# A change to a kernel

A Trainium2 kernel in Tile for eight cores. Each change is traced through the code before it is run; then its result is given, and at the end why.

## The inputs

From the reference program:

~~~python
kernel_name = 'mk_flamingo_gated_d1_seqx_r4_2bcc33'
~~~

The reference program's inputs, by name, type and shape, before any split over the cores:

~~~text
x: bfloat16 [8, 256, 512]
ctx_2048: bfloat16 [8, 256, 512]
mask_Bx1x2048_fk1: bfloat16 [8, 1, 512]
g_xattn: bfloat16 [1]
g_ffn: bfloat16 [1]
L0_xattn_Wq: bfloat16 [256, 256]
L0_xattn_bq: bfloat16 [256]
L0_xattn_Wk: bfloat16 [256, 256]
L0_xattn_bk: bfloat16 [256]
L0_xattn_Wv: bfloat16 [256, 256]
L0_xattn_bv: bfloat16 [256]
L0_ffn_Wr: bfloat16 [32, 512]
L0_ffn_U: bfloat16 [32, 512, 16]
L0_ffn_V: bfloat16 [32, 16, 512]
L0_ffn_attr: bfloat16 [32, 32]
L0_ffn_Wa: bfloat16 [1, 32]
~~~

## The kernel

This version passes the check below.

~~~python
from concourse import bass, mybir
from concourse.libnrt import PhysicalAddress
from concourse.masks import make_identity
from concourse.replica_groups import get_dma_mask_from_physical
import concourse.tile as tile
F32 = mybir.dt.float32
BF16 = mybir.dt.bfloat16
ALU = mybir.AluOpType
ACTF = mybir.ActivationFunctionType
ET = mybir.EngineType
AX = mybir.AxisListType
R8 = ("core_a", "core_b", "hbm")
T = 512
EPS = 1e-5
def input_shard_spec():
    return {
        "x": (R8, None, None),
        "ctx_2048": (R8, None, None),
        "mask_Bx1x2048_fk1": (R8, None, None),
    }
def logical_to_phys(logical, node):
    for k in range(128):
        pa = PhysicalAddress.from_phys(k, node_id=node)
        if pa.to_logical() == logical:
            return pa
    raise AssertionError(logical)
def kernel(tc: tile.TileContext, ins: dict, outs: list) -> None:
    nc = tc.nc
    x_d, c_d, m_d = ins["x"], ins["ctx_2048"], ins["mask_Bx1x2048_fk1"]
    out = outs[0]
    V, G, S, P = nc.vector, nc.gpsimd, nc.scalar, nc.tensor
    FG = [(0, 64), (64, 128), (192, 64)]
    with (
        tc.sbuf_pool(name="const", bufs=1) as cp,
        tc.sbuf_pool(name="work", bufs=2) as wp,
        tc.sbuf_pool(name="epool", bufs=6) as ep,
        tc.psum_pool(name="ps_s", bufs=3) as ps_s,
        tc.psum_pool(name="ps_acc", bufs=1) as ps_acc,
        tc.psum_pool(name="ps_w", bufs=1) as ps_w,
    ):
        x_sb = cp.tile([128, 2, T], BF16, name="x_sb")
        ctx_sb = cp.tile([128, 2, T], BF16, name="ctx_sb")
        w_sb = cp.tile([128, 3, 2, 256], BF16, name="w_sb")
        nc.sync.dma_start(out=x_sb[:], in_=x_d[0].rearrange("(a p) t -> p a t", p=128))
        S.dma_start(out=w_sb[:, 0], in_=ins["L0_xattn_Wk"].rearrange("(a p) c -> p a c", p=128))
        nc.sync.dma_start(out=ctx_sb[:], in_=c_d[0].rearrange("(a p) t -> p a t", p=128))
        S.dma_start(out=w_sb[:, 1], in_=ins["L0_xattn_Wq"].rearrange("(a p) c -> p a c", p=128))
        S.preload_act_table_set("natural_log_exp_and_others")
        nc.sync.dma_start(out=w_sb[:, 2], in_=ins["L0_xattn_Wv"].rearrange("(a p) c -> p a c", p=128))
        ident = cp.tile([128, 128], BF16, name="ident")
        ones = cp.tile([128, 512], BF16, name="ones")
        bpad = cp.tile([1, 2, 16, 32], BF16, name="bpad")
        wT = cp.tile([128, 2, 2, 16, 32], BF16, name="wT")
        V.memset(ones[:], 1.0)
        G.affine_select(ident[:], ones[:, 0:128], [[-1, 128]], ALU.is_equal, 0.0, base=0, channel_multiplier=1)
        V.memset(bpad[:], 0.0)
        V.memset(bpad[:, 0, :, 16:17], 1.0)
        V.memset(bpad[:, 1, :, 17:18], 999424.0)
        V.memset(wT[:], 0.0)
        bv_row = cp.tile([1, 256], BF16, name="bv_row")
        msk = cp.tile([128, 4], BF16, name="msk")
        gg = cp.tile([128, 2], BF16, name="gg")
        for bi, nm in enumerate(("L0_xattn_bk", "L0_xattn_bq")):
            G.dma_start(out=bpad[:, bi, :, 0:16], in_=ins[nm].rearrange("(o h d) -> o h d", o=1, d=16))
        G.dma_start(out=msk[:], in_=m_d[0, 0].rearrange("(p c) -> p c", c=4))
        G.dma_start(out=bv_row[:], in_=ins["L0_xattn_bv"].rearrange("(o c) -> o c", o=1))
        G.dma_start(out=gg[:, 0:1], in_=ins["g_xattn"].rearrange("(o c) -> o c", o=1).broadcast_to([128, 1]))
        G.dma_start(out=gg[:, 1:2], in_=ins["g_ffn"].rearrange("(o c) -> o c", o=1).broadcast_to([128, 1]))
        wr_sb = cp.tile([32, T], BF16, name="wr_sb")
        nc.sync.dma_start(out=wr_sb[:], in_=ins["L0_ffn_Wr"][:, :])
        attr_sb = cp.tile([32, 32], BF16, name="attr_sb")
        nc.sync.dma_start(out=attr_sb[:], in_=ins["L0_ffn_attr"][:, :])
        wa_sb = cp.tile([32, 1], BF16, name="wa_sb")
        nc.sync.dma_start(out=wa_sb[:], in_=ins["L0_ffn_Wa"].rearrange("o a -> a o"))
        u_sb = cp.tile([128, 32, 64], BF16, name="u_sb")
        nc.sync.dma_start(out=u_sb[:], in_=ins["L0_ffn_U"].rearrange("s (p c) r -> p s (c r)", c=4))
        v_sb = cp.tile([128, 4, T], BF16, name="v_sb")
        for qq in range(4):
            nc.sync.dma_start(
                out=v_sb[32 * qq : 32 * qq + 32],
                in_=ins["L0_ffn_V"].rearrange("s (m q) h -> q s m h", q=4)[qq],
            )
        xg = []
        for g, (lo, n) in enumerate(FG):
            xt = cp.tile([n, T], BF16, name=f"xg{g}")
            nc.sync.dma_start(out=xt[:], in_=x_d[0, lo : lo + n, :])
            xg.append(xt)
        st = cp.tile([128, 2, V.BN_STATS_DIM], F32, name="st")
        mv = cp.tile([128, 2, 2], F32, name="mv")
        xn = cp.tile([128, 2, T], BF16, name="xn")
        rstd = cp.tile([128, 2], F32, name="rstd")
        eps_t = cp.tile([128, 1], F32, name="eps_t")
        V.memset(eps_t[:], EPS)
        wvT = cp.tile([128, 2, 256], BF16, name="wvT")
        bias = cp.tile([128, 8], F32, name="bias")
        kT = cp.tile([128, 4, T], BF16, name="kT")
        qT = cp.tile([128, 4, T], BF16, name="qT")
        vaug = cp.tile([128, 4, 16, 17], BF16, name="vaug")
        def w_half(wi, o, pool, tag, eng):
            pt = pool.tile([128, 2, 128], BF16, name="pt", tag=tag)
            for a in range(2):
                P.transpose(pt[:, a], w_sb[:, wi, o, a * 128 : (a + 1) * 128], ident[:])
            eng(wT[:, wi, :, 8 * o : 8 * o + 8, 0:16], pt[:].rearrange("p a (h d) -> p a h d", d=16))
        def project(i, which, pool, tag, act=False):
            src = ctx_sb if which == 0 else xn
            dst = kT if which == 0 else qT
            pp = pool.tile([128, T], F32, name="pp", tag=tag)
            for a in range(2):
                P.matmul(
                    pp[:],
                    wT[:, which, a].rearrange("p h d -> p (h d)")[:, i * 128 : (i + 1) * 128],
                    src[:, a],
                    start=a == 0,
                    stop=a == 1,
                )
            o = dst[:, i].rearrange("k (c p) -> k c p", c=4)
            r = pp[:].rearrange("k (p c) -> k c p", c=4)
            b = bias[:, 4 * which + i : 4 * which + i + 1]
            if act:
                S.activation(o, r, ACTF.Identity, bias=b)
            else:
                V.tensor_scalar(o, r, b, None, ALU.add)
        def v_weights(pool, tag):
            pt = pool.tile([128, 2, 256], BF16, name="ptv", tag=tag)
            for a in range(2):
                for o in range(2):
                    P.transpose(pt[:, a, o * 128 : (o + 1) * 128], w_sb[:, 2, o, a * 128 : (a + 1) * 128], ident[:])
            V.tensor_copy(wvT[:], pt[:])
        def project_v(c2, pool, tag):
            pp = pool.tile([128, 2, 256], F32, name="ppv", tag=tag)
            for cc_ in range(2):
                c = 2 * c2 + cc_
                for a in range(2):
                    P.matmul(
                        pp[:, cc_],
                        ctx_sb[:, a].rearrange("k (p c) -> k c p", c=4)[:, c],
                        wvT[:, a],
                        start=a == 0,
                        stop=False,
                    )
                P.matmul(pp[:, cc_], ones[0:1, 0:128], bv_row[:], start=False, stop=True)
            for cc_ in range(2):
                c = 2 * c2 + cc_
                V.tensor_scalar(
                    vaug[:, c, :, 0:16], pp[:, cc_].rearrange("p (h d) -> p h d", d=16), msk[:, c : c + 1], None, ALU.mult
                )
        tg = cp.tile([128, 2], F32, name="tg")
        tmg = cp.tile([128, 4], F32, name="tmg")
        def gates():
            S.activation(tg[:], gg[:], ACTF.Exp, scale=2.0)
            V.tensor_scalar(tg[:], tg[:], 1.0, None, ALU.add)
            V.reciprocal(tg[:], tg[:])
            V.tensor_scalar(tg[:], tg[:], -2.0, 1.0, ALU.mult, ALU.add)
            V.tensor_scalar(tmg[:], msk[:], tg[:, 0:1], None, ALU.mult)
        xc = cp.tile([128, 2, T], BF16, name="xc")
        xcT = cp.tile([128, 4, 256], BF16, name="xcT")
        wrT = cp.tile([128, 4, 33], BF16, name="wrT")
        uc = cp.tile([128, 4, T], BF16, name="uc")
        aw = cp.tile([128, 32], F32, name="aw")
        us = cp.tile([128, T], F32, name="us")
        usb = cp.tile([128, T], BF16, name="usb")
        def prep_x(a):
            G.tensor_scalar(xc[:, a], x_sb[:, a], mv[:, a, 0:1], None, ALU.subtract)
            pt = ps_w.tile([128, 4, 128], BF16, name="ptx", tag="w")
            for c in range(4):
                P.transpose(pt[:, c], xc[:, a].rearrange("k (p c) -> k c p", c=4)[:, c], ident[:])
            V.tensor_copy(xcT[:, :, a * 128 : (a + 1) * 128], pt[:])
        def prep_router():
            wm = cp.tile([32, 1], F32, name="wm")
            wrc = cp.tile([32, T], BF16, name="wrc")
            V.tensor_reduce(wm[:], wr_sb[:], AX.X, ALU.add)
            V.tensor_scalar(wm[:], wm[:], 1.0 / T, None, ALU.mult)
            V.tensor_scalar(wrc[:], wr_sb[:], wm[:], None, ALU.subtract)
            pt = ps_w.tile([128, 5, 32], BF16, name="ptr", tag="w")
            for c in range(4):
                P.transpose(pt[:, c], wrc[:].rearrange("k (p c) -> k c p", c=4)[:, c], ident[0:32, 0:32])
            P.transpose(pt[0:32, 4], attr_sb[:], ident[0:32, 0:32])
            V.tensor_copy(wrT[:, :, 0:32], pt[:, 0:4])
            V.memset(wrT[:, :, 32:33], 1.0)
            atT = cp.tile([32, 32], BF16, name="atT")
            V.tensor_copy(atT[:], pt[0:32, 4])
            war = cp.tile([32, 128], BF16, name="war")
            V.tensor_copy(war[:], wa_sb[:].broadcast_to([32, 128]))
            pz = ps_w.tile([128, 32], F32, name="pz", tag="w")
            P.matmul(pz[:], war[:], atT[:], start=True, stop=True)
            S.activation(aw[:], pz[:], ACTF.Exp, scale=-1.0)
            V.tensor_scalar(aw[:], aw[:], 1.0, None, ALU.add)
            V.reciprocal(aw[:], aw[:])
        def prep_u():
            pu = ps_w.tile([128, T], F32, name="pu", tag="w")
            for c in range(4):
                P.matmul(
                    pu[:], ones[:, 0:128], u_sb[:, :, c * 16 : (c + 1) * 16], start=c == 0, stop=c == 3
                )
            um = cp.tile([128, T], F32, name="um")
            V.tensor_scalar(um[:], pu[:], 1.0 / T, None, ALU.mult)
            for c in range(4):
                G.tensor_tensor(
                    uc[:, c].rearrange("p (r s) -> p s r", r=16),
                    u_sb[:, :, c * 16 : (c + 1) * 16],
                    um[:].rearrange("p (s r) -> p s r", r=16),
                    ALU.subtract,
                )
        at_t = [cp.tile([128, 4, n], BF16, name=f"at{g}") for g, (lo, n) in enumerate(FG)]
        x2_t = [cp.tile([128, 4, n], BF16, name=f"x2_{g}") for g, (lo, n) in enumerate(FG)]
        sq_t = [cp.tile([128, 4, n], BF16, name=f"sq{g}") for g, (lo, n) in enumerate(FG)]
        GRP = [(0, 0), (1, 0), (1, 64), (2, 0)]
        lands = [cp.tile([n, 8, T], BF16, name=f"land{g}") for g, (lo, n) in enumerate(FG)]
        with tc.collective(
            replica_groups=[list(range(8))], shared_outs=[l[:] for l in lands], sems=3
        ) as cc:
            es = {}
            accs = {}
            def burst(n):
                i, c = divmod(n, 4)
                for pair in range(2):
                    sp = ps_s.tile([128, 2, T], F32, name="sp", tag="sp")
                    for jj in range(2):
                        j = pair * 2 + jj
                        P.matmul(
                            sp[:, jj],
                            kT[32 * j : 32 * j + 32, i, c * 128 : (c + 1) * 128],
                            qT[32 * j : 32 * j + 32, i, :],
                            start=True,
                            stop=True,
                        )
                    e = ep.tile([128, 2, T], BF16, name="e")
                    S.activation(e[:], sp[:], ACTF.Exp, scale=0.25)
                    es[n, pair] = e
            def pv(n, pair):
                i, c = divmod(n, 4)
                first = c == 0 and pair == 0
                if first:
                    accs[i] = ps_acc.tile([128, T], F32, name="acc", tag="acc")
                av = accs[i][:, 0:272].rearrange("p (c h e) -> p c h e", c=4, h=4)
                e = es.pop((n, pair))
                for jj in range(2):
                    j = pair * 2 + jj
                    for tcn in range(4):
                        P.matmul(
                            av[:, tcn, j],
                            e[:, jj, tcn * 128 : (tcn + 1) * 128],
                            vaug[:, c, 4 * i + j],
                            start=first and jj == 0 and tcn == 0,
                            stop=pair == 1 and c == 3 and jj == 1 and tcn == 3,
                            skip_group_check=True,
                        )
            def normalise(i, last):
                g, off = GRP[i]
                av = accs[i][:, 0:272].rearrange("p (c h e) -> p c h e", c=4, h=4)
                at, x2, sq = (t[:, :, off : off + 64] for t in (at_t[g], x2_t[g], sq_t[g]))
                r = wp.tile([128, 4, 4], F32, name="r")
                V.tensor_scalar(r[:], av[:, :, :, 16], 1e-36, None, ALU.max)
                V.reciprocal(r[:], r[:])
                V.tensor_tensor(r[:], r[:], tmg[:].unsqueeze(2).broadcast_to([128, 4, 4]), ALU.mult)
                V.tensor_tensor(
                    at.rearrange("p c (h d) -> p c h d", d=16),
                    av[:, :, :, 0:16],
                    r[:].unsqueeze(3).broadcast_to([128, 4, 4, 16]),
                    ALU.mult,
                )
                E = V if last else G
                E.tensor_tensor(x2, at, xcT[:, :, 64 * i : 64 * i + 64], ALU.add)
                E.tensor_tensor(sq, x2, x2, ALU.mult)
            def ffn(g):
                lo, n = FG[g]
                last = g == 2
                at, x2, sq = at_t[g], x2_t[g], sq_t[g]
                def bank(shape, nm):
                    if last:
                        return ps_s.tile(shape, F32, name=nm, tag="sp")
                    return ps_w.tile(shape, F32, name=nm, tag="w")
                sc = bank([n, 40], "sc")
                for c in range(4):
                    P.matmul(sc[:, 0:33], x2[:, c], wrT[:, c], start=c == 0, stop=c == 3)
                for c in range(4):
                    P.matmul(sc[:, 33:34], sq[:, c], ones[:, 0:1], start=c == 0, stop=c == 3)
                scs = wp.tile([n, 34], F32, name=f"scs{g}")
                V.tensor_copy(scs[:], sc[:, 0:34])
                hu = bank([128, 4, n], "hu")
                for m in range(4):
                    for c in range(4):
                        P.matmul(hu[:, m], uc[:, c, m * 128 : (m + 1) * 128], x2[:, c], start=c == 0, stop=c == 3)
                hus = wp.tile([128, 4, n], BF16, name=f"hus{g}")
                mean = wp.tile([n, 1], F32, name=f"mean{g}")
                var = wp.tile([n, 1], F32, name=f"var{g}")
                rs = wp.tile([n, 1], F32, name=f"rs{g}")
                V.tensor_scalar(mean[:], scs[:, 32:33], 1.0 / T, None, ALU.mult)
                V.tensor_tensor(var[:], mean[:], mean[:], ALU.mult)
                V.scalar_tensor_tensor(var[:], scs[:, 33:34], 1.0 / T, var[:], ALU.mult, ALU.subtract)
                S.activation(rs[:], var[:], ACTF.Ln, bias=eps_t[0:n])
                S.activation(rs[:], rs[:], ACTF.Exp, scale=-0.5)
                m8 = wp.tile([n, 8], F32, name=f"m8{g}")
                V.max(m8[:], scs[:, 0:32])
                d = wp.tile([n, 32], F32, name=f"d{g}")
                V.tensor_scalar(d[:], scs[:, 0:32], m8[:, 0:1], None, ALU.subtract)
                V.tensor_copy(hus[:], hu[:])
                p = wp.tile([n, 32], F32, name=f"p{g}")
                z = wp.tile([n, 1], F32, name=f"z{g}")
                S.activation(p[:], d[:], ACTF.Exp, scale=rs[:], accum_out=z[:])
                mp = wp.tile([n, 4, 32], BF16, name=f"mp{g}")
                s2 = wp.tile([n, 1], F32, name=f"s2{g}")
                ga = wp.tile([n, 1], F32, name=f"ga{g}")
                junk = wp.tile([n, 32], F32, name=f"junk{g}")
                V.scalar_tensor_tensor(
                    mp[:],
                    scs[:, 0:32].unsqueeze(1).broadcast_to([n, 4, 32]),
                    m8[:, 1:2],
                    p[:].unsqueeze(1).broadcast_to([n, 4, 32]),
                    ALU.is_ge,
                    ALU.mult,
                    accum_out=s2[:],
                )
                yield
                xa = bank([n, T], "xa")
                for c in range(4):
                    P.matmul(xa[:, c * 128 : (c + 1) * 128], at[:, c], ident[:], start=True, stop=True)
                xs = wp.tile([n, T], F32, name=f"xs{g}")
                V.tensor_tensor(
                    xs[:].rearrange("k (p c) -> k c p", c=4),
                    xa[:].rearrange("k (c p) -> k c p", c=4),
                    xg[g][:].rearrange("k (p c) -> k c p", c=4),
                    ALU.add,
                )
                yield
                gx = bank([128, n], "gx")
                P.matmul(gx[:], mp[:].rearrange("k q s -> k (q s)"), ident[0:n, 0:n], start=True, stop=True)
                hg = wp.tile([128, 4, n], BF16, name=f"hg{g}")
                V.tensor_tensor(hg[:], gx[:].unsqueeze(1).broadcast_to([128, 4, n]), hus[:], ALU.mult)
                V.scalar_tensor_tensor(junk[:], mp[:, 0], 4.0, aw[0:n], ALU.mult, ALU.mult, accum_out=ga[:])
                rr = wp.tile([n, 1], F32, name=f"rr{g}")
                co = wp.tile([n, 1], F32, name=f"co{g}")
                V.scalar_tensor_tensor(rr[:], z[:], 4e-8, s2[:], ALU.mult, ALU.add)
                V.reciprocal(rr[:], rr[:])
                V.tensor_tensor(co[:], ga[:], rr[:], ALU.mult)
                V.tensor_scalar(co[:], co[:], 0.8, 3.6, ALU.mult, ALU.add)
                V.tensor_tensor(co[:], co[:], rr[:], ALU.mult)
                V.tensor_tensor(co[:], co[:], rs[:], ALU.mult)
                V.tensor_tensor(co[:], co[:], tg[0:n, 1:2], ALU.mult)
                yield
                y = bank([n, T], "y")
                for m in range(4):
                    P.matmul(y[:], hg[:, m], v_sb[:, m], start=m == 0, stop=m == 3)
                yo = wp.tile([n, T], BF16, name=f"yo{g}")
                V.scalar_tensor_tensor(yo[:], y[:], co[:], xs[:], ALU.mult, ALU.add)
                send(g, yo)
            def send(g, yo):
                lo, n = FG[g]
                sem = cc.sems[g]
                for arm in tc.SwitchCoreId([ET.Pool, ET.SP], n=128):
                    base = arm.logical - arm.logical % 8
                    rank = arm.logical % 8
                    pas = [logical_to_phys(base + r, arm.node_id_4) for r in range(8)]
                    masks = [get_dma_mask_from_physical(pa.phys, pas[0].phys) for pa in pas]
                    if rank:
                        cc.remote_dma(
                            lands[g][:, rank],
                            yo[:],
                            remote_sem=sem,
                            pid=pas[0].pnc,
                            routing_id=pas[0].rid,
                            dma_engine_mask=masks[rank],
                        )
                    else:
                        if g == 0:
                            cc.wait_entry_barrier(synchronizes=[l[:] for l in lands])
                        nc.sync.dma_start(out=out[0, lo : lo + n, :], in_=yo[:])
                        cc.wait_inc(sem, sum(bin(m).count("1") for m in masks[1:]), acquire=[lands[g][:]])
                        nc.sync.dma_start(
                            out=out[1:8, lo : lo + n, :].rearrange("b t h -> t b h"), in_=lands[g][:, 1:8]
                        )
            with tc.manual_schedule(engines={ET.PE}):
                w_half(0, 0, ps_s, "sp", S.copy)
                w_half(1, 0, ps_s, "sp", V.tensor_copy)
                bps = ps_acc.tile([128, 8], F32, name="bps", tag="acc")
                for n in range(8):
                    P.matmul(
                        bps[:, n : n + 1],
                        bpad[:, n // 4].rearrange("o h d -> o (h d)")[:, (n % 4) * 128 : (n % 4 + 1) * 128],
                        ones[0:1, 0:1],
                        start=True,
                        stop=True,
                    )
                S.copy(bias[:], bps[:])
                for a in range(2):
                    V.bn_stats(st[:, a], x_sb[:, a])
                    V.bn_aggr(mv[:, a], st[:, a : a + 1])
                S.activation(rstd[:], mv[:, :, 1], ACTF.Ln, bias=eps_t[:])
                S.activation(rstd[:], rstd[:], ACTF.Exp, scale=-0.5)
                for a in range(2):
                    V.tensor_scalar(xn[:, a], x_sb[:, a], mv[:, a, 0:1], rstd[:, a : a + 1], ALU.subtract, ALU.mult)
                project(0, 0, ps_s, "sp", act=True)
                project(0, 1, ps_s, "sp")
                burst(0)
                v_weights(ps_w, "w")
                for c in range(4):
                    G.tensor_copy(vaug[:, c, :, 16], msk[:, c : c + 1].broadcast_to([128, 16]))
                project_v(0, ps_w, "w")
                gens = {}
                def step(g):
                    def run():
                        if g not in gens:
                            gens[g] = ffn(g)
                        next(gens[g], None)
                    return run
                fill = {
                    0: [lambda: project_v(1, ps_w, "w"), gates, lambda: w_half(0, 1, ps_w, "w", V.tensor_copy)],
                    1: [lambda: project(1, 0, ps_w, "w"), lambda: w_half(1, 1, ps_w, "w", V.tensor_copy)],
                    2: [lambda: project(1, 1, ps_w, "w")],
                    3: [lambda: prep_x(0), lambda: prep_x(1)],
                    4: [lambda: project(2, 0, ps_w, "w"), prep_router],
                    5: [lambda: project(2, 1, ps_w, "w"), prep_u],
                    6: [lambda: project(3, 0, ps_w, "w")],
                    7: [lambda: project(3, 1, ps_w, "w")],
                    8: [step(0)],
                    9: [step(0)],
                    10: [step(0)],
                    11: [step(0)],
                    12: [step(1)],
                    13: [step(1)],
                    14: [step(1)],
                    15: [step(1)],
                }
                for n in range(16):
                    if n < 15:
                        burst(n + 1)
                    if n > 0:
                        pv(n - 1, 1)
                        if n % 4 == 0:
                            normalise(n // 4 - 1, False)
                    if n % 4 != 0:
                        pv(n, 0)
                    for f in fill[n]:
                        f()
                    if n % 4 == 0:
                        pv(n, 0)
                pv(15, 1)
                normalise(3, True)
                for _ in range(4):
                    step(2)()
~~~

## The check

Each version is built for the chip and then run in the instruction-level simulator with its race detector on. The run must end, and the outputs must be finite and agree with the reference within bounds. A version can fail by a data race, a semaphore race, a deadlock, NaN or inf, wrong values, a read of memory that it has not written, or a refusal by the build. The simulator fills memory that was never written with NaN and refuses most reads of bytes that still belong to an earlier tile. Tile gives a tile its slot at its first write; tiles of one tag take their slots in the order in which the code first writes them, while other ready work may be reordered; a deadlock over slots is found when the kernel is built.

## Change 1, to the kernel above

~~~diff
--- before.py
+++ after.py
@@ -41,29 +41,34 @@
         x_sb = cp.tile([128, 2, T], BF16, name="x_sb")
         ctx_sb = cp.tile([128, 2, T], BF16, name="ctx_sb")
         w_sb = cp.tile([128, 3, 2, 256], BF16, name="w_sb")
-        nc.sync.dma_start(out=x_sb[:], in_=x_d[0].rearrange("(a p) t -> p a t", p=128))
+        nc.sync.dma_start(out=x_sb[:, 0], in_=x_d[0, 0:128, :])
+        S.dma_start(out=x_sb[:, 1], in_=x_d[0, 128:256, :])
         S.dma_start(out=w_sb[:, 0], in_=ins["L0_xattn_Wk"].rearrange("(a p) c -> p a c", p=128))
         nc.sync.dma_start(out=ctx_sb[:], in_=c_d[0].rearrange("(a p) t -> p a t", p=128))
         S.dma_start(out=w_sb[:, 1], in_=ins["L0_xattn_Wq"].rearrange("(a p) c -> p a c", p=128))
         S.preload_act_table_set("natural_log_exp_and_others")
         nc.sync.dma_start(out=w_sb[:, 2], in_=ins["L0_xattn_Wv"].rearrange("(a p) c -> p a c", p=128))
         ident = cp.tile([128, 128], BF16, name="ident")
-        ones = cp.tile([128, 512], BF16, name="ones")
+        ones = cp.tile([128, 128], BF16, name="ones")
+        zeros = cp.tile([128, 512], BF16, name="zeros")
         bpad = cp.tile([1, 2, 16, 32], BF16, name="bpad")
         wT = cp.tile([128, 2, 2, 16, 32], BF16, name="wT")
         V.memset(ones[:], 1.0)
-        G.affine_select(ident[:], ones[:, 0:128], [[-1, 128]], ALU.is_equal, 0.0, base=0, channel_multiplier=1)
+        G.affine_select(ident[:], ones[:], [[-1, 128]], ALU.is_equal, 0.0, base=0, channel_multiplier=1)
         V.memset(bpad[:], 0.0)
+        G.memset(zeros[:], 0.0)
         V.memset(bpad[:, 0, :, 16:17], 1.0)
         V.memset(bpad[:, 1, :, 17:18], 999424.0)
         V.memset(wT[:], 0.0)
-        bv_row = cp.tile([1, 256], BF16, name="bv_row")
+        eps_t = cp.tile([128, 1], F32, name="eps_t")
+        V.memset(eps_t[:], EPS)
+        bvb = cp.tile([128, 256], BF16, name="bvb")
         msk = cp.tile([128, 4], BF16, name="msk")
         gg = cp.tile([128, 2], BF16, name="gg")
         for bi, nm in enumerate(("L0_xattn_bk", "L0_xattn_bq")):
             G.dma_start(out=bpad[:, bi, :, 0:16], in_=ins[nm].rearrange("(o h d) -> o h d", o=1, d=16))
         G.dma_start(out=msk[:], in_=m_d[0, 0].rearrange("(p c) -> p c", c=4))
-        G.dma_start(out=bv_row[:], in_=ins["L0_xattn_bv"].rearrange("(o c) -> o c", o=1))
+        G.dma_start(out=bvb[:], in_=ins["L0_xattn_bv"].rearrange("(o c) -> o c", o=1).broadcast_to([128, 256]))
         G.dma_start(out=gg[:, 0:1], in_=ins["g_xattn"].rearrange("(o c) -> o c", o=1).broadcast_to([128, 1]))
         G.dma_start(out=gg[:, 1:2], in_=ins["g_ffn"].rearrange("(o c) -> o c", o=1).broadcast_to([128, 1]))
         wr_sb = cp.tile([32, T], BF16, name="wr_sb")
@@ -89,8 +94,6 @@
         mv = cp.tile([128, 2, 2], F32, name="mv")
         xn = cp.tile([128, 2, T], BF16, name="xn")
         rstd = cp.tile([128, 2], F32, name="rstd")
-        eps_t = cp.tile([128, 1], F32, name="eps_t")
-        V.memset(eps_t[:], EPS)
         wvT = cp.tile([128, 2, 256], BF16, name="wvT")
         bias = cp.tile([128, 8], F32, name="bias")
         kT = cp.tile([128, 4, T], BF16, name="kT")
@@ -116,7 +119,10 @@
             o = dst[:, i].rearrange("k (c p) -> k c p", c=4)
             r = pp[:].rearrange("k (p c) -> k c p", c=4)
             b = bias[:, 4 * which + i : 4 * which + i + 1]
-            if act:
+            if act == "split":
+                S.activation(o[:, 0:2], r[:, 0:2], ACTF.Identity, bias=b)
+                V.tensor_scalar(o[:, 2:4], r[:, 2:4], b, None, ALU.add)
+            elif act:
                 S.activation(o, r, ACTF.Identity, bias=b)
             else:
                 V.tensor_scalar(o, r, b, None, ALU.add)
@@ -126,23 +132,28 @@
                 for o in range(2):
                     P.transpose(pt[:, a, o * 128 : (o + 1) * 128], w_sb[:, 2, o, a * 128 : (a + 1) * 128], ident[:])
             V.tensor_copy(wvT[:], pt[:])
-        def project_v(c2, pool, tag):
-            pp = pool.tile([128, 2, 256], F32, name="ppv", tag=tag)
-            for cc_ in range(2):
-                c = 2 * c2 + cc_
+        bvm = cp.tile([128, 4, 256], BF16, name="bvm")
+        def project_v():
+            pp = ps_s.tile([128, 4, 256], F32, name="ppv", tag="sp")
+            for c in range(4):
                 for a in range(2):
                     P.matmul(
-                        pp[:, cc_],
+                        pp[:, c],
                         ctx_sb[:, a].rearrange("k (p c) -> k c p", c=4)[:, c],
                         wvT[:, a],
                         start=a == 0,
-                        stop=False,
+                        stop=a == 1,
                     )
-                P.matmul(pp[:, cc_], ones[0:1, 0:128], bv_row[:], start=False, stop=True)
-            for cc_ in range(2):
-                c = 2 * c2 + cc_
-                V.tensor_scalar(
-                    vaug[:, c, :, 0:16], pp[:, cc_].rearrange("p (h d) -> p h d", d=16), msk[:, c : c + 1], None, ALU.mult
+            return pp
+        def evac_v(pp):
+            for c in range(4):
+                V.scalar_tensor_tensor(
+                    vaug[:, c, :, 0:16],
+                    pp[:, c].rearrange("p (h d) -> p h d", d=16),
+                    msk[:, c : c + 1],
+                    bvm[:, c].rearrange("p (h d) -> p h d", d=16),
+                    ALU.mult,
+                    ALU.add,
                 )
         tg = cp.tile([128, 2], F32, name="tg")
         tmg = cp.tile([128, 4], F32, name="tmg")
@@ -159,12 +170,15 @@
         aw = cp.tile([128, 32], F32, name="aw")
         us = cp.tile([128, T], F32, name="us")
         usb = cp.tile([128, T], BF16, name="usb")
-        def prep_x(a):
-            G.tensor_scalar(xc[:, a], x_sb[:, a], mv[:, a, 0:1], None, ALU.subtract)
-            pt = ps_w.tile([128, 4, 128], BF16, name="ptx", tag="w")
-            for c in range(4):
-                P.transpose(pt[:, c], xc[:, a].rearrange("k (p c) -> k c p", c=4)[:, c], ident[:])
-            V.tensor_copy(xcT[:, :, a * 128 : (a + 1) * 128], pt[:])
+        def prep_x():
+            for a in range(2):
+                V.tensor_scalar(xc[:, a], x_sb[:, a], mv[:, a, 0:1], None, ALU.subtract)
+            pt = ps_w.tile([128, 2, 4, 128], BF16, name="ptx", tag="w")
+            for a in range(2):
+                for c in range(4):
+                    P.transpose(pt[:, a, c], xc[:, a].rearrange("k (p c) -> k c p", c=4)[:, c], ident[:])
+            for a in range(2):
+                V.tensor_copy(xcT[:, :, a * 128 : (a + 1) * 128], pt[:, a])
         def prep_router():
             wm = cp.tile([32, 1], F32, name="wm")
             wrc = cp.tile([32, T], BF16, name="wrc")
@@ -288,16 +302,36 @@
                 V.tensor_scalar(mean[:], scs[:, 32:33], 1.0 / T, None, ALU.mult)
                 V.tensor_tensor(var[:], mean[:], mean[:], ALU.mult)
                 V.scalar_tensor_tensor(var[:], scs[:, 33:34], 1.0 / T, var[:], ALU.mult, ALU.subtract)
-                S.activation(rs[:], var[:], ACTF.Ln, bias=eps_t[0:n])
-                S.activation(rs[:], rs[:], ACTF.Exp, scale=-0.5)
+                if last:
+                    S.activation(rs[:], var[:], ACTF.Ln, bias=eps_t[0:n])
+                    S.activation(rs[:], rs[:], ACTF.Exp, scale=-0.5)
+                else:
+                    G.tensor_scalar(rs[:], var[:], EPS, -0.5, ALU.add, ALU.pow)
                 m8 = wp.tile([n, 8], F32, name=f"m8{g}")
                 V.max(m8[:], scs[:, 0:32])
                 d = wp.tile([n, 32], F32, name=f"d{g}")
                 V.tensor_scalar(d[:], scs[:, 0:32], m8[:, 0:1], None, ALU.subtract)
-                V.tensor_copy(hus[:], hu[:])
                 p = wp.tile([n, 32], F32, name=f"p{g}")
                 z = wp.tile([n, 1], F32, name=f"z{g}")
                 S.activation(p[:], d[:], ACTF.Exp, scale=rs[:], accum_out=z[:])
+                V.tensor_copy(hus[:], hu[:])
+                xs = wp.tile([n, T], F32, name=f"xs{g}")
+                def attn_back(dst, start):
+                    for c in range(4):
+                        P.matmul(
+                            dst[:, c * 128 : (c + 1) * 128], at[:, c], ident[:], start=start, stop=True,
+                            skip_group_check=True,
+                        )
+                if last:
+                    xa = bank([n, T], "xa")
+                    attn_back(xa, True)
+                    V.tensor_tensor(
+                        xs[:].rearrange("k (p c) -> k c p", c=4),
+                        xa[:].rearrange("k (c p) -> k c p", c=4),
+                        xg[g][:].rearrange("k (p c) -> k c p", c=4),
+                        ALU.add,
+                    )
+                yield
                 mp = wp.tile([n, 4, 32], BF16, name=f"mp{g}")
                 s2 = wp.tile([n, 1], F32, name=f"s2{g}")
                 ga = wp.tile([n, 1], F32, name=f"ga{g}")
@@ -311,18 +345,6 @@
                     ALU.mult,
                     accum_out=s2[:],
                 )
-                yield
-                xa = bank([n, T], "xa")
-                for c in range(4):
-                    P.matmul(xa[:, c * 128 : (c + 1) * 128], at[:, c], ident[:], start=True, stop=True)
-                xs = wp.tile([n, T], F32, name=f"xs{g}")
-                V.tensor_tensor(
-                    xs[:].rearrange("k (p c) -> k c p", c=4),
-                    xa[:].rearrange("k (c p) -> k c p", c=4),
-                    xg[g][:].rearrange("k (p c) -> k c p", c=4),
-                    ALU.add,
-                )
-                yield
                 gx = bank([128, n], "gx")
                 P.matmul(gx[:], mp[:].rearrange("k q s -> k (q s)"), ident[0:n, 0:n], start=True, stop=True)
                 hg = wp.tile([128, 4, n], BF16, name=f"hg{g}")
@@ -338,6 +360,15 @@
                 V.tensor_tensor(co[:], co[:], rs[:], ALU.mult)
                 V.tensor_tensor(co[:], co[:], tg[0:n, 1:2], ALU.mult)
                 yield
+                if not last:
+                    xa = bank([n, T], "xa")
+                    attn_back(xa, True)
+                    V.tensor_tensor(
+                        xs[:].rearrange("k (p c) -> k c p", c=4),
+                        xa[:].rearrange("k (c p) -> k c p", c=4),
+                        xg[g][:].rearrange("k (p c) -> k c p", c=4),
+                        ALU.add,
+                    )
                 y = bank([n, T], "y")
                 for m in range(4):
                     P.matmul(y[:], hg[:, m], v_sb[:, m], start=m == 0, stop=m == 3)
@@ -369,9 +400,17 @@
                         nc.sync.dma_start(
                             out=out[1:8, lo : lo + n, :].rearrange("b t h -> t b h"), in_=lands[g][:, 1:8]
                         )
-            with tc.manual_schedule(engines={ET.PE}):
+            with tc.manual_schedule(engines={ET.PE, ET.DVE, ET.Activation}):
+                warm = ps_w.tile([128, T], F32, name="warm", tag="w")
+                for _ in range(9):
+                    P.matmul(warm[:], zeros[:, 0:128], zeros[:], start=True, stop=True)
+                V.bn_stats(st[:, 0], x_sb[:, 0])
+                V.bn_stats(st[:, 1], x_sb[:, 1])
+                for a in range(2):
+                    V.bn_aggr(mv[:, a], st[:, a : a + 1])
+                S.activation(rstd[:], mv[:, :, 1], ACTF.Ln, bias=eps_t[:])
+                S.activation(rstd[:], rstd[:], ACTF.Exp, scale=-0.5)
                 w_half(0, 0, ps_s, "sp", S.copy)
-                w_half(1, 0, ps_s, "sp", V.tensor_copy)
                 bps = ps_acc.tile([128, 8], F32, name="bps", tag="acc")
                 for n in range(8):
                     P.matmul(
@@ -382,20 +421,21 @@
                         stop=True,
                     )
                 S.copy(bias[:], bps[:])
-                for a in range(2):
-                    V.bn_stats(st[:, a], x_sb[:, a])
-                    V.bn_aggr(mv[:, a], st[:, a : a + 1])
-                S.activation(rstd[:], mv[:, :, 1], ACTF.Ln, bias=eps_t[:])
-                S.activation(rstd[:], rstd[:], ACTF.Exp, scale=-0.5)
+                for _ in range(2):
+                    P.matmul(warm[:], zeros[:, 0:128], zeros[:], start=True, stop=True)
+                w_half(1, 0, ps_s, "sp", V.tensor_copy)
                 for a in range(2):
                     V.tensor_scalar(xn[:, a], x_sb[:, a], mv[:, a, 0:1], rstd[:, a : a + 1], ALU.subtract, ALU.mult)
                 project(0, 0, ps_s, "sp", act=True)
-                project(0, 1, ps_s, "sp")
-                burst(0)
                 v_weights(ps_w, "w")
+                project(0, 1, ps_s, "sp", act="split")
                 for c in range(4):
                     G.tensor_copy(vaug[:, c, :, 16], msk[:, c : c + 1].broadcast_to([128, 16]))
-                project_v(0, ps_w, "w")
+                    V.tensor_scalar(bvm[:, c], bvb[:], msk[:, c : c + 1], None, ALU.mult)
+                ppv = project_v()
+                gates()
+                burst(0)
+                evac_v(ppv)
                 gens = {}
                 def step(g):
                     def run():
@@ -403,22 +443,22 @@
                             gens[g] = ffn(g)
                         next(gens[g], None)
                     return run
+                def proj(i, w):
+                    return lambda: project(i, w, ps_w, "w")
                 fill = {
-                    0: [lambda: project_v(1, ps_w, "w"), gates, lambda: w_half(0, 1, ps_w, "w", V.tensor_copy)],
-                    1: [lambda: project(1, 0, ps_w, "w"), lambda: w_half(1, 1, ps_w, "w", V.tensor_copy)],
-                    2: [lambda: project(1, 1, ps_w, "w")],
-                    3: [lambda: prep_x(0), lambda: prep_x(1)],
-                    4: [lambda: project(2, 0, ps_w, "w"), prep_router],
-                    5: [lambda: project(2, 1, ps_w, "w"), prep_u],
-                    6: [lambda: project(3, 0, ps_w, "w")],
-                    7: [lambda: project(3, 1, ps_w, "w")],
-                    8: [step(0)],
+                    0: [lambda: w_half(0, 1, ps_w, "w", V.tensor_copy), lambda: w_half(1, 1, ps_w, "w", V.tensor_copy)],
+                    1: [proj(1, 0)],
+                    2: [proj(1, 1)],
+                    3: [prep_x],
+                    4: [prep_u],
+                    5: [proj(2, 0)],
+                    6: [proj(2, 1), prep_router],
+                    7: [proj(3, 0)],
+                    8: [proj(3, 1)],
                     9: [step(0)],
-                    10: [step(0)],
                     11: [step(0)],
-                    12: [step(1)],
+                    12: [step(0)],
                     13: [step(1)],
-                    14: [step(1)],
                     15: [step(1)],
                 }
                 for n in range(16):
@@ -430,11 +470,12 @@
                             normalise(n // 4 - 1, False)
                     if n % 4 != 0:
                         pv(n, 0)
-                    for f in fill[n]:
+                    for f in fill.get(n, []):
                         f()
                     if n % 4 == 0:
                         pv(n, 0)
+                step(1)()
                 pv(15, 1)
                 normalise(3, True)
-                for _ in range(4):
+                for _ in range(3):
                     step(2)()
~~~

### Trace

1. Hunks in order.
   - Loads: `x_sb` arrives in two DMAs. `ones` shrinks to 128 columns. New `zeros` [128,512]. `eps_t` moves up. `bv_row` becomes the broadcast `bvb` [128,256].
   - `project` gains an `act == "split"` branch with two readers of one PSUM bank.
   - `project_v` becomes one `ppv` [128,4,256] F32 in tag "sp" with a separate `evac_v`; new `bvm`.
   - `prep_x` uses one `ptx` [128,2,4,128] BF16 in tag "w", and the subtract moves to V.
   - `ffn`: `rs` by `ALU.pow` on G when not last; `hus` copy later; `xa` moved; two yields instead of three.
   - `manual_schedule` now covers PE, DVE and Activation. `warm` is in tag "w", and the prologue order changes.
   - `fill`, `step` counts and tail change.

2. Input bytes. `x_sb[:, 0]` takes rows 0..127 and `x_sb[:, 1]` rows 128..255, which is what `"(a p) t -> p a t"` with p=128 gave. Does any user of `ones` still go past column 128? Uses are `ones[0:1, 0:1]` (bps), `ones[:, 0:128]` (prep_u), `ones[:, 0:1]` (ffn) and `ones[:]` for `ident`. The old wide slice has no reader left. `eps_t` is written by `V.memset(eps_t[:], EPS)` ahead of the first Ln, and `zeros` by `G.memset`, before the warm matmuls.

3. Bank sizes. "sp" slots are 2·512·4 = 4096 B, two banks each, so three slots are six banks; acc and w add one each, total eight. `ppv` is 4·256·4 = 4096 B: c=0,1 in the first bank, c=2,3 in the second, and no matmul crosses. `ptx` is 2·4·128·2 = 2048 B, exactly one bank. `warm` is 2048 B. The PSUM total is unchanged at eight banks.

4. `has_written` in `ppv`. Group c=1 starts with `start=a == 0`, which clears the bits of the whole bank, c=0 included. The Trainium skill's PSUM page says that bits are cleared, not data. Group c=0 has already had both its matmuls and adds nothing more, so its sum stands. Transposes in `ptx` never accumulate, and their 128-element runs pair evenly.

5. V values. Old: (ctx·Wv + bv)·msk. New: `pp*msk + bvm` with `bvm = bvb*msk`. The operand order (in0, scalar, in1, op0, op1) matches the other `scalar_tensor_tensor` calls. One PSUM tensor input, `pp`, and one SBUF tensor, `bvm`; the limit of one PSUM tensor input holds. The bf16 `bvm` adds no rounding where the mask is 0 or 1. Column 16 is written by the G copy, before pv.

6. Split evacuation. ACT reads c=0,1 and DVE reads c=2,3 of the same `pp` bank. Is this a collision, since the skill's PSUM page says reads against reads collide? Both go through one tile, and Tile serialises any same-bank pair of two engines within a tensor. They write disjoint columns of `qT` and cover c=0..3.

7. Slots for "sp" in the prologue, three slots: pt(0,0) s0, pt(1,0) s1, pp(0,0) s2, pp(0,1) s0, ppv s1, sp(0,0) s2, sp(0,1) s0. pp(0,0) is read by ACT before sp(0,0) is written; pp(0,1) by the split before sp(0,1). `evac_v(ppv)` stands after `burst(0)`: can that deadlock? The next claimant of the tag, sp(1,0) in `burst(1)`, is traced after `evac_v`. DVE reaches `evac_v` with gates and bvm right ahead of it, and nothing ahead of it needs a later PE instruction. No cycle.

8. Slot for "w". `warm` is written nine times, then twice more before `w_half(1, 0, ...)`. Between these nothing else claims tag "w": `w_half(0, 0, ps_s...)` uses "sp" and bps uses "acc". The next claimant, `v_weights`, comes after the last warm matmul. Nobody reads `warm`, so its release hangs on PE alone.

9. Fixed ACT and DVE order. ACT: Ln, Exp (needs both bn_aggr), S.copy wT, S.copy bias, Identity, half Identity, gates Exp, burst exps. Each operand comes from an earlier-traced instruction. Does ACT waiting for x block PE in a circle? The bn chain needs DMAs and V memsets only. The acc slot goes from bps, read by `S.copy(bias...)`, to pv(0,0).

10. Main loop. n=0: burst(1), w_half twice, pv(0,0). n=1: burst(2), pv(0,1), pv(1,0), proj(1,0). n=2: proj(1,1); n=3: burst(4) needs group 1 of kT and qT. It is traced after both. The weights of group 1 are heads 4..7, in half 0. Group 2 (5, 6) precedes burst(8) at n=7; group 3 (7, 8) precedes burst(12) at n=11. Half 1 is written at n=0.
    At n=4: pv(3,1), normalise(0), prep_u, pv(4,0). normalise needs `xcT` (n=3) and `tmg` (gates); both are earlier. The acc slot is freed by V's reads before pv(4,0). Live `e` tiles peak at e(n-1,1), two of n, two of n+1: five of six.

11. `ffn` steps. g=0 at 9, 11, 12; g=1 at 13, 15 and after the loop; g=2 three times. With two yields, three `next` calls reach `send`. normalise(1) and normalise(2), at n=8 and n=12, fill at_t[1] before step 13. `uc` (4) and `wrT`, `aw` (6) precede step 9. The single "w" slot takes sc, hu | gx | xa, y; each is evacuated in its own step: `scs`, `hus`, `hg`, `xs`, `yo`. `hus` is read only in the second step and `xs` only by `yo`. For last, sc, hu, xa take "sp" slots that the finished exps free.

12. `G.tensor_scalar(rs[:], var[:], EPS, -0.5, ALU.add, ALU.pow)`: `rs`, `var` are SBUF, legal for a Pool operand. (var+eps)^-0.5 equals exp(-0.5·ln(var+eps)). Could var+eps be negative and give NaN? `xcT` is centred per row over T, `wrT` column 32 gives the sum, and the variance over T is near the data's spread, far above eps. Whether Pool accepts pow, the Trainium skill does not say; only the builder could refuse it.

13. Pool waits. On rank 0, `cc.wait_inc` of send(0) at step 12 may stand ahead of the pow of g=1. Ranks 1..7 fill `lands[0]` from their own `yo`, which depends on nothing that rank 0 produces later. Delay only. normalise(2)'s G work is traced before it. The semaphores and their counts are unchanged.

14. Space. New per partition: 1024 (`zeros`) − 768 (`ones`) + 512 + 2048 − 512 = 2304 B, a small growth.

15. Weighing. No fault follows from the printed lines. The riskiest new access is `ppv` held across `burst(0)`, closed by `evac_v(ppv)` standing ahead of `burst(1)`; next is the split read, closed by same-bank serialisation within a tile. Pow on Pool remains a small risk of refusal. The forecast is that the version should pass.

Verdict before the run: it passes the check (chance of passing: 80 in 100).

### Result

The version was refused by the build.

~~~text
AssertionError: tensor_scalar on nc.gpsimd: op0=add and op1=pow must each be one of bypass, add, subtract, mult, max, min, is_equal, is_gt, is_ge, is_le, is_lt, the Pool engine's TENSOR_SCALAR op set (neuron-cc: NCC_IXCG966 "Instruction engine check failed (Pool)"; a bit-vector op pair is a Vector-engine-only form there, NCC_IBIR766). not_equal and the bit-vector ops run on nc.vector.tensor_scalar; divide, pow, mod and abs_max on neither engine's tensor_scalar
~~~

## Trying a fix

The message refuses a `tensor_scalar` on `nc.gpsimd` with op0=add and op1=pow: Pool's listed ops include add but no pow, and pow runs on neither engine's `tensor_scalar`. The only such call is the change's `G.tensor_scalar(rs[:], var[:], EPS, -0.5, ALU.add, ALU.pow)` in the `else` of `ffn`, built for g=0 and g=1. Step 12 left this legality open, and step 15 forecast a pass. A repair has to supply (var + EPS)^-0.5 before the Exp into `p` with ops that build. Moving the same line to `V` would be refused too. The `Ln`/`Exp` pair that the `last` branch keeps gives the value, so all three groups can use it. No other printed call uses `ALU.pow`; the rest of the change stays.

~~~diff
--- before.py
+++ after.py
@@ -303,9 +303,6 @@
                 V.tensor_tensor(var[:], mean[:], mean[:], ALU.mult)
                 V.scalar_tensor_tensor(var[:], scs[:, 33:34], 1.0 / T, var[:], ALU.mult, ALU.subtract)
-                if last:
-                    S.activation(rs[:], var[:], ACTF.Ln, bias=eps_t[0:n])
-                    S.activation(rs[:], rs[:], ACTF.Exp, scale=-0.5)
-                else:
-                    G.tensor_scalar(rs[:], var[:], EPS, -0.5, ALU.add, ALU.pow)
+                S.activation(rs[:], var[:], ACTF.Ln, bias=eps_t[0:n])
+                S.activation(rs[:], rs[:], ACTF.Exp, scale=-0.5)
                 m8 = wp.tile([n, 8], F32, name=f"m8{g}")
                 V.max(m8[:], scs[:, 0:32])
~~~

The refused op is gone, and the pair is the one that passed before the change. The Activation order is now fixed, but the Exp into `p` already waited there for `rs` and `d`, so the pair adds no cycle: `var` needs only work traced earlier. No tile is added. The remaining risk is a second fault that the refusal hid, in the new prologue order or the `ppv` slot; it looks small. Chance of passing: 88 in 100.

The patched version passed the check.

The run confirms that the patched version builds and passes, so no second fault showed in the simulator; it was not run on a chip. The patch cures the fault for the check: the refused operation is gone and `rs` keeps its formula. It gives up one part of the change, the move of this inverse root from the Activation engine to Pool for `g` 0 and 1. No other printed line needs the same mending.

## Why change 1 failed

The deciding rule is the builder's, and comes from its message: both operators of a Pool `tensor_scalar` have to belong to that instruction's own set, whatever memory the operands are in. Before the change these lines were safe because every group took the inverse root through `ACTF.Ln` and `ACTF.Exp` on `S`, and no printed line used a power.

On a chip. The build refuses this version, so no program exists and nothing reaches a chip.

The trace in hindsight. Step 12 reached the line and stopped short there: "SBUF, legal for a Pool operand" checked memory and algebra, then left the operator open with "only the builder could refuse it". Step 15 counted that as a small risk. The printed code gave a hint: in the earlier kernel every Pool `tensor_scalar` or `tensor_tensor` uses subtract, add or mult, and `ALU.pow` appears nowhere. A new operator on that engine and instruction form deserved to be the riskiest place, ahead of the `ppv` slot.

Step 13 rests on a false premise, that `cc.wait_inc` holds Pool ahead of the power. `cc.wait_inc` by default only declares a coming count and holds no engine; this core's later accesses to `lands[g]` wait for it.

The recount of slots, `e` tiles and the 2304 B growth agrees with the code, and the patched version passed with those parts unchanged.

To carry over. When a change moves arithmetic to a Pool `tensor_scalar`, check each of its two operators against the set that instruction allows, separately from operand memory and shape; `pow` is outside it on both engines' `tensor_scalar`.
